# A change to a kernel

A Trainium2 kernel in raw Bass. Each change is traced through the code before it is run; then its result is given, and at the end why.

## The inputs

The reference program's inputs, by name, type and shape:

~~~text
x: float32 [64, 32, 512]
itok_B_8_3872: int32 [64]
L0_cond_log_dt: float32 [32]
L0_cond_C: float32 [32, 64, 2]
L0_cond_log_A_real: float32 [32, 64]
L0_cond_A_imag: float32 [32, 64]
L0_cond_D: float32 [32]
L0_ffn_w_gate: float32 [1376, 512]
L0_ffn_w_up: float32 [1376, 512]
L0_ffn_w_down: float32 [512, 1376]
L0_ffn_s_gate: float32 [1]
L0_ffn_s_up: float32 [1]
L0_ffn_s_down: float32 [1]
~~~

## The kernel

This version passes the check below.

~~~python
from contextlib import ExitStack
import concourse.bass as bass
from concourse import mybir
P = 128
ALU = mybir.AluOpType
ACT = mybir.ActivationFunctionType
AX = mybir.AxisListType
BF16 = mybir.dt.bfloat16
F32 = mybir.dt.float32
I32 = mybir.dt.int32
ROUND = 1.5 * 2.0 ** 23
EPS = 1e-5
SQRT7 = 7.0 ** 0.5
LOG2E = 1.4426950408889634
LN2_HI, LN2_LO = 0.693145751953125, 1.42860677e-06
TWO_PI = (6.28125, 0.0019352436065673828, 6.3618434e-08)
HALF_PI = 1.5707963267948966
def adaln_ffn(nc, x, length, log_dt, C, log_A_real, A_imag, Dskip,
              w_gate, w_up, w_down, s_gate, s_up, s_down, out):
    B, H, L = x.shape
    N = log_A_real.shape[1]
    I = w_gate.shape[0]
    assert B * 2 == P and L == 4 * P and N * 2 == P and w_gate.shape[1] == L
    T = B * H // P
    KB = L // P
    IB = -(-I // P)
    IR = I - (IB - 1) * P
    HG = H // 2
    JB = 32
    JA = L // JB
    CH = [(0, 416), (416, 512), (928, I - 928)]
    NC = len(CH)
    IG = -(-IB // 2)
    SPLIT = 6
    IT_SPLIT = 6
    k_back = nc.dram_tensor("k_back", [H, L + P], F32, kind="Internal")
    with ExitStack() as ctx:
        def sb(name, shape, dt=F32):
            return ctx.enter_context(nc.sbuf_tensor(name, shape, dt))
        def psum(name):
            return ctx.enter_context(nc.psum_tensor(name, [P, 512], F32))
        def sem(name):
            return ctx.enter_context(nc.semaphore(name))
        gate_ps = [psum("gate_ps0"), psum("gate_ps1")]
        up_ps = [psum("up_ps0"), psum("up_ps1")]
        tr_act_ps = psum("tr_act_ps")
        tr_dve_ps = psum("tr_dve_ps")
        conv_ps = psum("conv_ps")
        down_ps = psum("down_ps")
        wt_ps = [up_ps[0], up_ps[1], gate_ps[0], gate_ps[1]]
        DOWN_ACT, DOWN_DVE = (0, 2, 4, 5), (1, 3)
        def down_bank(g):
            return conv_ps if g in DOWN_DVE else down_ps
        ident = sb("ident", [P, P])
        ident_bf = sb("ident_bf", [P, P], BF16)
        averaging = sb("averaging", [P, P])
        zeros = sb("zeros", [HG, P])
        round_col = sb("round_col", [P, 1])
        unround_col = sb("unround_col", [P, 1])
        steps = sb("steps", [P, L])
        par_in = sb("par_in", [HG, 5, 2, N])
        c_in = sb("c_in", [HG, 2, N, 2])
        ldt_in = sb("ldt_in", [HG, 2])
        par = sb("par", [P, 5, HG])
        ex = sb("ex", [P, 2, HG])
        ek = sb("ek", [P, 2 * HG])
        er = sb("er", [P, 2 * HG])
        eq = sb("eq", [P, 2 * HG])
        ei = sb("ei", [P, 2 * HG], I32)
        es = sb("es", [P, 2 * HG], I32)
        em = sb("em", [P, 2 * HG])
        avec = sb("avec", [P, 2, HG])
        inv_a2 = sb("inv_a2", [P, 3, HG])
        dta = sb("dta", [P, 2, 2, HG])
        tk = sb("tk", [P, 2 * HG])
        tr = sb("tr", [P, 2 * HG])
        trig = sb("trig", [P, 2, 2 * HG])
        tz = sb("tz", [P, 2, 2 * HG])
        tq = sb("tq", [P, 2, 2 * HG])
        tw = sb("tw", [P, 2 * HG])
        cs = sb("cs", [P, 2, HG])
        c1 = sb("c1", [P, 2, HG])
        c2 = sb("c2", [P, 2, HG])
        f = sb("f", [P, 2, 2 * HG, JB + 1])
        ka = sb("ka", [P, 2, HG, JA])
        kb1 = sb("kb1", [P, HG, JB])
        d_sel = sb("d_sel", [P, JA])
        d_row = sb("d_row", [P, HG, JB])
        d_in = sb("d_in", [P, HG])
        k_sb = sb("k_sb", [3 * 32, HG, JB])
        raw = [sb("raw_gate", [P, IB, L]), sb("raw_up", [P, IB, L]), sb("raw_down", [P, KB, I])]
        tern = [sb("tern_gate", [P, IB, L], BF16), sb("tern_up", [P, IB, L], BF16),
                sb("tern_down", [P, KB, I], BF16)]
        gate_t = sb("gate_t", [P, KB, I], BF16)
        up_t = sb("up_t", [P, KB, I], BF16)
        down_t = sb("down_t", [P, IB, L], BF16)
        wsum = sb("wsum", [P, 3, 2])
        weps = sb("weps", [P, 3])
        winv = sb("winv", [P, 3])
        scl = sb("scl", [P, 3])
        wscale = sb("wscale", [P, 3])
        wscale_dn = sb("wscale_dn", [P, 1])
        len_i = sb("len_i", [P, 1], I32)
        lens = sb("lens", [P, 1])
        x_in = [sb(f"x_in{p}", [P, L]) for p in range(2)]
        x_res = [sb(f"x_res{p}", [P, L]) for p in range(2)]
        toep = [sb(f"toep{p}", [P, 2, L]) for p in range(2)]
        x_t = sb("x_t", [P, KB, P])
        y = sb("y", [P, L])
        y_r = sb("y_r", [P, L])
        y_q = sb("y_q", [P, L], BF16)
        ysum = [sb(f"ysum{p}", [P, 1]) for p in range(2)]
        ybe = sb("ybe", [P, 1])
        yinv = sb("yinv", [P, 1])
        yscale = sb("yscale", [P, 1])
        beta = [sb(f"beta{p}", [P, 1]) for p in range(2)]
        gu_scale = [sb(f"gu_scale{p}", [P, 2]) for p in range(2)]
        q_t = [sb(f"q_t{p}", [P, KB, P], BF16) for p in range(2)]
        g2 = [sb(f"g2_{p}", [P, 512]) for p in range(2)]
        inter = sb("inter", [P, I])
        imax = sb("imax", [P, NC])
        gamma = sb("gamma", [P, 1])
        gam127 = sb("gam127", [P, 1])
        iscale = sb("iscale", [P, 1])
        oscale = [sb(f"oscale{p}", [P, 1]) for p in range(2)]
        inter_q = sb("inter_q", [P, I], BF16)
        i_t = sb("i_t", [P, IB, P], BF16)
        o_sb = [sb(f"o_sb{p}", [P, L]) for p in range(2)]
        pt = [inter[:, i * HG * JB // 2:(i + 1) * HG * JB // 2] for i in range(4)]
        steps_i = o_sb[0][:].bitcast(I32)
        par_loaded = sem("par_loaded")
        d_loaded = sem("d_loaded")
        rest_loaded = sem("rest_loaded")
        w_loaded = [[sem(f"w_loaded{m}{i}") for i in range(2)] for m in range(3)]
        x_loaded = [sem(f"x_loaded{p}") for p in range(2)]
        res_loaded = [sem(f"res_loaded{p}") for p in range(2)]
        toep_loaded = [sem(f"toep_loaded{p}") for p in range(2)]
        stored = [sem(f"stored{p}") for p in range(2)]
        k_zeroed = sem("k_zeroed")
        k_stored = [sem(f"k_stored{i}") for i in range(3)]
        pool_step = sem("pool_step")
        cs_inputs = sem("cs_inputs")
        cs_ready = sem("cs_ready")
        pool_consts = sem("pool_consts")
        dve_consts = sem("dve_consts")
        dve_step = sem("dve_step")
        zeros_ready = sem("zeros_ready")
        par_packed = sem("par_packed")
        ident_ready = sem("ident_ready")
        par_turned = sem("par_turned")
        par_copied = sem("par_copied")
        tables_ready = sem("tables_ready")
        k_summed = sem("k_summed")
        k_ready = sem("k_ready")
        w_summed = sem("w_summed")
        w_mean_ps = sem("w_mean_ps")
        winv_ready = sem("winv_ready")
        w_rounded = sem("w_rounded")
        w_tern = [[sem(f"w_tern{m}{i}") for i in range(2)] for m in range(3)]
        w_turned = sem("w_turned")
        w_copied = sem("w_copied")
        down_turned = sem("down_turned")
        down_act_copied = sem("down_act_copied")
        down_dve_copied = sem("down_dve_copied")
        xt_turned = sem("xt_turned")
        xt_copied = sem("xt_copied")
        conv_done = sem("conv_done")
        y_masked = sem("y_masked")
        y_summed = sem("y_summed")
        yscale_ready = sem("yscale_ready")
        y_rounded = sem("y_rounded")
        y_quant = sem("y_quant")
        q_turned = sem("q_turned")
        q_copied = sem("q_copied")
        gu_done = sem("gu_done")
        relu_done = sem("relu_done")
        g2_ready = sem("g2_ready")
        inter_ready = sem("inter_ready")
        inter_quant = sem("inter_quant")
        last_quant = sem("last_quant")
        it_turned = sem("it_turned")
        it_act_copied = sem("it_act_copied")
        it_dve_copied = sem("it_dve_copied")
        down_done = sem("down_done")
        out_ready = sem("out_ready")
        def wait(eng, s, v):
            if not isinstance(v, int) or v > 0:
                eng.wait_ge(s, v)
        def weight_part(m, i):
            first, n = (SPLIT * P, I) if m == 2 else (SPLIT, IB)
            cut = slice(0, first) if i == 0 else slice(first, n)
            return (slice(None), slice(None), cut) if m == 2 else (slice(None), cut, slice(None))
        def in_dram(t, tile, half):
            return t[:, bass.ds(2 * tile + half, 1), :].rearrange("b h s -> b (h s)")
        def half_rows(half):
            return slice(half * B, (half + 1) * B)
        LOOP0, LOOP1 = 2, T - 2
        def iterations(eng, body, last=T):
            for m in range(LOOP0):
                body(m, m // 2, m % 2, m)
            with eng.Fori(LOOP0 // 2, LOOP1 // 2) as i:
                for p in range(2):
                    body(2 * i + p, i, p, None)
            for m in range(LOOP1, last + 1):
                body(m, m // 2, m % 2, m)
        def down_blocks(g):
            c, bank = 2 * g, down_bank(g)[:].bitcast(BF16)
            if c < IB - 1:
                return down_t[:, c:c + 2, :], bank.rearrange("p (c o) -> p c o", c=2)
            return down_t[0:IR, c, :], bank[0:IR, 0:L]
        PAR_LOADS, REST_LOADS = 5, 5
        K_EARLY = 4
        K_PARTS = [(0, 0, K_EARLY), (0, K_EARLY, HG), (1, 0, HG)]
        block = ctx.enter_context(nc.Block())
        @block.sync
        def _(sp):
            for dst, src in (
                (par_in[:, 0], log_A_real.rearrange("(g h) n -> h g n", g=2)),
                (par_in[:, 1], A_imag.rearrange("(g h) n -> h g n", g=2)),
                (c_in[:].rearrange("h g n c -> h g (n c)"), C.rearrange("(g h) n c -> h g (n c)", g=2)),
            ):
                sp.dma_start(dst, src).then_inc(par_loaded, 16)
            def load_x(tile, p):
                for half in range(2):
                    sp.dma_start(x_in[p][half_rows(half), :], in_dram(x, tile, half)).then_inc(x_loaded[p], 16)
            def load_inner(m, w):
                full = w[0:(IB - 1) * P, :].rearrange("(c p) k -> p c k", p=P)
                sp.dma_start(raw[m][:, 0:SPLIT, :], full[:, 0:SPLIT, :]).then_inc(w_loaded[m][0], 16)
                sp.dma_start(raw[m][:, SPLIT:IB - 1, :], full[:, SPLIT:, :]).then_inc(w_loaded[m][1], 16)
                sp.dma_start(raw[m][0:IR, IB - 1, :], w[(IB - 1) * P:I, :]).then_inc(w_loaded[m][1], 16)
            load_inner(0, w_gate)
            load_inner(1, w_up)
            load_x(0, 0)
            load_x(1, 1)
            down_rows = w_down.rearrange("(c p) i -> p c i", p=P)
            for i in range(2):
                s = weight_part(2, i)
                sp.dma_start(raw[2][s], down_rows[s]).then_inc(w_loaded[2][i], 16)
            sp.wait_ge(zeros_ready, 1)
            for g in range(2):
                heads = k_back.ap()[g * HG:(g + 1) * HG]
                sp.dma_start(heads[:, L:L + P], zeros[:]).then_inc(k_zeroed, 16)
            def load_toep(tile, p):
                src = bass.AP(k_back, (2 * tile) * (L + P), [[1, P], [L + P, 2], [1, L]])
                sp.dma_start(toep[p][:], src).then_inc(toep_loaded[p], 16)
            def store_k(i):
                g, h0, h1 = K_PARTS[i]
                sp.wait_ge(k_ready, i + 1)
                dst = k_back.ap()[g * HG + h0:g * HG + h1, 0:L].rearrange("h (a b) -> a h b", b=JB)
                sp.dma_start(dst, k_sb[32 * i:32 * i + JA, h0:h1, :]).then_inc(k_stored[i], 16)
            store_k(0)
            sp.wait_ge(k_zeroed, 32)
            sp.wait_ge(k_stored[0], 16)
            load_toep(0, 0)
            load_toep(1, 1)
            store_k(1)
            store_k(2)
            sp.wait_ge(k_stored[1], 16)
            sp.wait_ge(k_stored[2], 16)
            def body(m, j, p, k):
                n = m + 2
                if k is None or k < T - 2:
                    sp.wait_ge(xt_turned, n - 1)
                    load_x(n, p)
                    sp.wait_ge(conv_done, n - 1)
                    load_toep(n, p)
                if k is None or k >= 2:
                    sp.wait_ge(out_ready, m - 1)
                    for half in range(2):
                        sp.dma_start(in_dram(out, m - 2, half), o_sb[p][half_rows(half), :]).then_inc(stored[p], 16)
                if k is None or k < T:
                    for half in range(2):
                        sp.dma_start(x_res[p][half_rows(half), :], in_dram(x, m, half)).then_inc(res_loaded[p], 16)
            iterations(sp, body, T + 1)
            for p in range(2):
                sp.wait_ge(stored[p], 32 * (T // 2))
        @block.gpsimd
        def _(pool):
            nc.gpsimd.memset(ident[:], 0.0).then_inc(pool_consts, 1)
            nc.gpsimd.iota(steps_i, pattern=[[1, L]], base=0, channel_multiplier=0).then_inc(pool_consts, 1)
            pool.wait_ge(pool_consts, 1)
            nc.gpsimd.affine_select(out=ident[:], in_=ident[:], compare_op=ALU.not_equal, fill=1.0, base=0,
                                    pattern=[[-1, P]], channel_multiplier=1).then_inc(pool_consts, 1)
            for dst, src in (
                (len_i[0:B], length.rearrange("(b a) -> b a", a=1)),
                (len_i[B:P], length.rearrange("(b a) -> b a", a=1)),
                (scl[:, 0:1], bass.AP(s_gate.tensor, 0, [[0, P], [1, 1]])),
                (scl[:, 1:2], bass.AP(s_up.tensor, 0, [[0, P], [1, 1]])),
                (scl[:, 2:3], bass.AP(s_down.tensor, 0, [[0, P], [1, 1]])),
            ):
                pool.dma_start(dst, src).then_inc(rest_loaded, 16)
            def weight_round(m, i):
                pool.wait_ge(winv_ready, m + 1)
                s = weight_part(m, i)
                nc.gpsimd.tensor_scalar(raw[m][s], raw[m][s], winv[:, m:m + 1], ROUND,
                                        ALU.mult, ALU.add).then_inc(w_rounded, 1)
            steps_done = [0]
            def step(ins):
                ins.then_inc(pool_step, 1)
                steps_done[0] += 1
                pool.wait_ge(pool_step, steps_done[0])
            def both(a):
                return a.broadcast_to([P, 2, HG])
            tt = nc.gpsimd.tensor_tensor
            pool.wait_ge(cs_inputs, 1)
            w = f[:, :, 0:HG, 1]
            tt(c1[:], w, both(par[:, 2:3]), ALU.mult)
            step(tt(c2[:], w, both(par[:, 3:4]), ALU.mult))
            tt(cs[:, 0], c1[:, 0], c2[:, 1], ALU.subtract)
            step(tt(cs[:, 1], c1[:, 1], c2[:, 0], ALU.add))
            tt(c1[:], cs[:], both(avec[:, 0:1]), ALU.mult)
            step(tt(c2[:], cs[:], both(avec[:, 1:2]), ALU.mult))
            tt(cs[:, 0], c1[:, 0], c2[:, 1], ALU.add)
            step(tt(cs[:, 1], c1[:, 1], c2[:, 0], ALU.subtract))
            tt(cs[:], cs[:], both(inv_a2[:, 2:3]), ALU.mult).then_inc(cs_ready, 1)
            for m in range(2):
                for i in range(2):
                    weight_round(m, i)
            weight_round(2, 0)
            pool.wait_ge(w_rounded, 5)
            s = weight_part(2, 0)
            nc.gpsimd.tensor_scalar(tern[2][s], raw[2][s], 1.0, -ROUND, ALU.mult, ALU.add).then_inc(w_tern[2][0], 1)
        @block.tensor
        def _(pe):
            pe.wait_ge(pool_consts, 3)
            pe.wait_ge(par_packed, 1)
            for i in range(5):
                mm = pe.transpose(tr_act_ps[:, i * HG:(i + 1) * HG],
                                  par_in[:, i].rearrange("h g n -> h (g n)"), ident[0:HG, 0:HG])
            mm.then_inc(par_turned, 1)
            def mean(m):
                pe.wait_ge(w_summed, 2 * (m + 1))
                wait(pe, winv_ready, m)
                for i in range(2):
                    mm = pe.matmul(down_ps[:, m:m + 1], averaging[:], wsum[:, m, i:i + 1],
                                   start=(i == 0), stop=(i == 1))
                mm.then_inc(w_mean_ps, 1)
            def xt(n, j, p):
                pe.wait_ge(x_loaded[p], 32 * (j + 1))
                wait(pe, xt_copied, n)
                wait(pe, it_act_copied, n - 2)
                for i in range(KB):
                    mm = pe.transpose(tr_act_ps[:, i * P:(i + 1) * P], x_in[p][:, i * P:(i + 1) * P], ident[:])
                mm.then_inc(xt_turned, 1)
            def conv(n, j, p):
                pe.wait_ge(xt_copied, n + 1)
                pe.wait_ge(toep_loaded[p], 16 * (j + 1))
                wait(pe, y_masked, n)
                for i in range(KB):
                    for half in range(2):
                        mm = pe.matmul(conv_ps[half * B:(half + 1) * B, 0:L - i * P],
                                       x_t[:, i, half * B:(half + 1) * B], toep[p][:, half, i * P:L],
                                       start=(i == 0), stop=(i == KB - 1))
                mm.then_inc(conv_done, 1)
            def qt(n):
                pe.wait_ge(y_quant, n + 1)
                wait(pe, q_copied, n)
                wait(pe, it_dve_copied, n - 1)
                for i in range(KB):
                    mm = pe.transpose(tr_dve_ps[:, i * P // 2:(i + 1) * P // 2].bitcast(BF16),
                                      y_q[:, i * P:(i + 1) * P], ident_bf[:])
                mm.then_inc(q_turned, 1)
            def turn_inner(m, g0, groups):
                for g in groups:
                    k = g0 + g
                    pe.wait_ge(w_tern[m][0 if 2 * g + 2 <= SPLIT else 1], 1)
                    wait(pe, w_copied, k - 3)
                    bank = wt_ps[k % 4][:].bitcast(BF16).rearrange("p (k c) -> p k c", k=KB)
                    for c in range(2 * g, min(2 * g + 2, IB)):
                        r = P if c < IB - 1 else IR
                        o = (c - 2 * g) * P
                        for i in range(KB):
                            mm = pe.transpose(bank[:, i, o:o + r], tern[m][0:r, c, i * P:(i + 1) * P],
                                              ident_bf[0:r, 0:r])
                    mm.then_inc(w_turned, 1)
            def turn_down(g):
                pe.wait_ge(w_tern[2][0 if 2 * g + 2 <= SPLIT else 1], 1)
                if g in DOWN_DVE:
                    pe.wait_ge(y_masked, 2)
                    wait(pe, down_dve_copied, DOWN_DVE.index(g))
                else:
                    wait(pe, down_act_copied, DOWN_ACT.index(g))
                bank = down_bank(g)[:].bitcast(BF16).rearrange("p (c o) -> p c o", c=2)
                for c in range(2 * g, min(2 * g + 2, IB)):
                    r = P if c < IB - 1 else IR
                    for i in range(KB):
                        mm = pe.transpose(bank[0:r, c - 2 * g, i * P:(i + 1) * P],
                                          tern[2][:, i, c * P:c * P + r], ident_bf[:])
                mm.then_inc(down_turned, 1)
            def keep_clock(n):
                for _ in range(n):
                    pe.matmul(conv_ps[:], ident_bf[:], steps[:, 0:L // 2].bitcast(BF16), start=True, stop=True)
            mean(0)
            pe.wait_ge(ident_ready, 1)
            pe.wait_ge(par_copied, 1)
            xt(0, 0, 0)
            mean(1)
            keep_clock(5)
            turn_inner(0, 0, range(3))
            pe.wait_ge(tables_ready, 1)
            def k_head(i, h):
                g = K_PARTS[i][0]
                one, rows_g = slice(g * N, g * N + 1), slice(g * N, (g + 1) * N)
                dst = tr_dve_ps[32 * i:32 * i + JA, h * JB:(h + 1) * JB]
                pe.matmul(dst, d_sel[one, :], d_row[one, h], start=True, stop=False)
                pe.matmul(dst, ka[rows_g, 0, h], kb1[rows_g, h], start=False, stop=False)
                return pe.matmul(dst, ka[rows_g, 1, h], f[rows_g, 1, h, 0:JB], start=False, stop=True)
            for h in range(K_EARLY):
                mm = k_head(0, h)
            mm.then_inc(k_summed, 1)
            for h in range(HG):
                k_head(2, h)
                if h >= K_EARLY:
                    mm = k_head(1, h)
            mm.then_inc(k_summed, 1)
            turn_inner(0, 0, range(3, IG))
            keep_clock(3)
            turn_inner(1, IG, range(0, 2))
            keep_clock(3)
            conv(0, 0, 0)
            mean(2)
            xt(1, 0, 1)
            turn_inner(1, IG, range(2, IG))
            conv(1, 0, 1)
            pe.wait_ge(k_ready, 3)
            qt(0)
            pe.wait_ge(w_copied, 2 * IG)
            def products(m, p, c):
                c0, cn = CH[c]
                bank = (NC * p + c) % 2
                pe.wait_ge(q_copied, m + 1)
                wait(pe, relu_done, NC * m + c - 1)
                wait(pe, inter_ready, NC * m + c - 1)
                for i in range(KB):
                    pe.matmul(gate_ps[bank][:, 0:cn], q_t[p][:, i, :], gate_t[:, i, c0:c0 + cn],
                              start=(i == 0), stop=(i == KB - 1))
                    mm = pe.matmul(up_ps[bank][:, 0:cn], q_t[p][:, i, :], up_t[:, i, c0:c0 + cn],
                                   start=(i == 0), stop=(i == KB - 1))
                mm.then_inc(gu_done, 1)
            def turn_inter(m, k):
                if k == T:
                    pe.wait_ge(y_masked, T)
                    keep_clock(8)
                    pe.wait_ge(last_quant, 1)
                else:
                    pe.wait_ge(inter_quant, m)
                pe.wait_ge(xt_copied, m + 2 if k is None else min(k + 2, T))
                for c in range(IT_SPLIT):
                    mm = pe.transpose(tr_act_ps[:, c * P // 2:(c + 1) * P // 2].bitcast(BF16),
                                      inter_q[:, c * P:(c + 1) * P], ident_bf[:])
                mm.then_inc(it_turned, 1)
                if k == T:
                    pe.wait_ge(inter_quant, m)
                pe.wait_ge(q_copied, m + 1 if k is None else min(k + 1, T))
                for c in range(IT_SPLIT, IB):
                    r = P if c < IB - 1 else IR
                    o = (c - IT_SPLIT) * P // 2
                    mm = pe.transpose(tr_dve_ps[0:r, o:o + P // 2].bitcast(BF16),
                                      inter_q[:, c * P:c * P + r], ident_bf[:])
                mm.then_inc(it_turned, 1)
            def down(m, k):
                pe.wait_ge(it_act_copied, m)
                if k == 1:
                    pe.wait_ge(down_act_copied, len(DOWN_ACT))
                    pe.wait_ge(down_dve_copied, len(DOWN_DVE))
                wait(pe, out_ready, m - 1)
                for c in range(IB):
                    if c == IT_SPLIT:
                        pe.wait_ge(it_dve_copied, m)
                    r = P if c < IB - 1 else IR
                    mm = pe.matmul(down_ps[:], i_t[0:r, c, :], down_t[0:r, c, :],
                                   start=(c == 0), stop=(c == IB - 1))
                mm.then_inc(down_done, 1)
            def body(m, j, p, k):
                if k is None or k < T:
                    products(m, p, 0)
                if k is None or k >= 1:
                    turn_inter(m, k)
                if k == 0:
                    turn_down(0)
                if k is None or k < T:
                    products(m, p, 1)
                    if k == 0:
                        turn_down(1)
                    products(m, p, 2)
                    if k == 0:
                        turn_down(2)
                if k is None or k < T - 2:
                    xt(m + 2, j + 1, p)
                if k == 0:
                    turn_down(3)
                if k is None or k >= 1:
                    down(m, k)
                if k is None or k < T - 1:
                    qt(m + 1)
                if k == 0:
                    turn_down(4)
                    pe.wait_ge(down_dve_copied, 2)
                if k is None or k < T - 2:
                    conv(m + 2, j + 1, p)
                if k == 0:
                    turn_down(5)
            iterations(pe, body)
        @block.scalar
        def _(act):
            def part(tensors, m, i):
                return tensors[m][weight_part(m, i)]
            def weight_sum(m, i):
                act.wait_ge(w_loaded[m][i], 16 if m == 2 or i == 0 else 32)
                nc.scalar.activation(part(tern, m, i), part(raw, m, i), ACT.Abs,
                                     accum_out=wsum[:, m, i:i + 1]).then_inc(w_summed, 1)
            def weight_tern(m, i):
                act.wait_ge(w_rounded, 2 * m + i + 1)
                nc.scalar.activation(part(tern, m, i), part(raw, m, i), ACT.Sign,
                                     bias=unround_col[:]).then_inc(w_tern[m][i], 1)
            def down_copy(g):
                act.wait_ge(down_turned, g + 1)
                dst, src = down_blocks(g)
                nc.scalar.activation(dst, src, ACT.Sign).then_inc(down_act_copied, 1)
            def xt_copy(n):
                act.wait_ge(xt_turned, n + 1)
                nc.scalar.copy(x_t[:].rearrange("p k t -> p (k t)"), tr_act_ps[:]).then_inc(xt_copied, 1)
            def y_sum(n, p):
                act.wait_ge(y_masked, n + 1)
                nc.scalar.activation(y_r[:], y[:], ACT.Abs, accum_out=ysum[p][:]).then_inc(y_summed, 1)
            def y_round(n):
                act.wait_ge(yscale_ready, n + 1)
                nc.scalar.activation(y_r[:], y[:], ACT.Identity, bias=round_col[:],
                                     scale=yscale[:]).then_inc(y_rounded, 1)
            for g in range(2):
                act.dma_start(ldt_in[:, g:g + 1],
                              log_dt[g * HG:(g + 1) * HG].rearrange("(h a) -> h a", a=1)).then_inc(par_loaded, 16)
            for g in range(2):
                act.dma_start(d_in[g * N:g * N + 1],
                              Dskip[g * HG:(g + 1) * HG].rearrange("(a h) -> a h", a=1)).then_inc(d_loaded, 16)
            act.wait_ge(dve_consts, 1)
            weight_sum(0, 0)
            weight_sum(0, 1)
            weight_sum(1, 0)
            weight_sum(1, 1)
            weight_tern(0, 0)
            weight_tern(0, 1)
            xt_copy(0)
            weight_tern(1, 0)
            weight_sum(2, 0)
            weight_sum(2, 1)
            xt_copy(1)
            y_sum(0, 0)
            y_round(0)
            def body(m, j, p, k):
                def relu_square(c):
                    cn = CH[c][1]
                    bank = (NC * p + c) % 2
                    act.wait_ge(gu_done, NC * m + c + 1)
                    wait(act, inter_ready, NC * m + c - 1)
                    nc.scalar.activation(g2[bank][:, 0:cn], gate_ps[bank][:, 0:cn], ACT.Relu,
                                         scale=gu_scale[p][:, 0:1]).then_inc(relu_done, 1)
                    act.wait_ge(relu_done, NC * m + c + 1)
                    nc.scalar.activation(g2[bank][:, 0:cn], g2[bank][:, 0:cn],
                                         ACT.Square).then_inc(g2_ready, 1)
                if k == 1:
                    down_copy(5)
                if k is None or k < T:
                    act.wait_ge(yscale_ready, m + 1)
                    relu_square(0)
                if k is None or k < T - 1:
                    y_sum(m + 1, 1 - p)
                if k == 0:
                    down_copy(0)
                if k is None or k >= 1:
                    act.wait_ge(it_turned, 2 * m - 1)
                    nc.scalar.copy(i_t[:, 0:IT_SPLIT, :].rearrange("p c t -> p (c t)"),
                                   tr_act_ps[:, 0:IT_SPLIT * P // 2].bitcast(BF16)).then_inc(it_act_copied, 1)
                if k is None or k < T:
                    relu_square(1)
                if k is None or k < T - 1:
                    y_round(m + 1)
                if k is None or k < T:
                    relu_square(2)
                if k == 0:
                    down_copy(2)
                if k is None or k < T - 2:
                    xt_copy(m + 2)
                if k == 0:
                    down_copy(4)
            iterations(act, body)
        @block.vector
        def _(dve):
            v = nc.vector
            count = [0]
            def mark(ins):
                ins.then_inc(dve_step, 1)
                count[0] += 1
                return count[0]
            def after(n):
                dve.wait_ge(dve_step, n)
            def step(ins):
                after(mark(ins))
            v.memset(f[:, :, :, 0], 0.0)
            v.memset(round_col[:], ROUND)
            v.memset(unround_col[:], -ROUND)
            for m in range(2):
                v.memset(raw[m][IR:P, IB - 1, :], 0.0)
            v.memset(averaging[:], 1.0 / (I * L)).then_inc(dve_consts, 1)
            v.memset(zeros[:], 0.0).then_inc(zeros_ready, 1)
            v.memset(d_sel[:, 0:JA - 1], 0.0)
            v.memset(d_sel[:, JA - 1:JA], 1.0)
            v.memset(d_row[:], 0.0)
            dve.wait_ge(pool_consts, 3)
            v.tensor_copy(steps[:], steps_i)
            v.tensor_copy(ident_bf[:], ident[:]).then_inc(ident_ready, 1)
            dve.wait_ge(par_loaded, 16 * PAR_LOADS)
            v.tensor_copy(par_in[:, 2], c_in[:, :, :, 0])
            v.tensor_copy(par_in[:, 3], c_in[:, :, :, 1])
            v.tensor_copy(par_in[:, 4], ldt_in[:].rearrange("h (g a) -> h g a", a=1).broadcast_to([HG, 2, N])
                          ).then_inc(par_packed, 1)
            dve.wait_ge(par_turned, 1)
            v.tensor_copy(par[:].rearrange("p i h -> p (i h)"), tr_act_ps[:, 0:5 * HG]).then_inc(par_copied, 1)
            dve.wait_ge(par_copied, 1)
            FACT = [1.0]
            for d in range(1, 8):
                FACT.append(FACT[-1] * d)
            arg = par[:, 0:5:4]
            two = [t[:].rearrange("p (i h) -> p i h", i=2) for t in (ek, er, eq, ei, es)]
            k, r, q, i, s = two
            step(v.tensor_scalar(k, arg, LOG2E, ROUND, ALU.mult, ALU.add))
            step(v.tensor_scalar(k, k, ROUND, -127.0, ALU.subtract, ALU.max))
            step(v.scalar_tensor_tensor(out=r, in0=k, scalar=-LN2_HI, in1=arg, op0=ALU.mult, op1=ALU.add))
            n = mark(v.scalar_tensor_tensor(out=r, in0=k, scalar=-LN2_LO, in1=r, op0=ALU.mult, op1=ALU.add))
            ni = mark(v.tensor_scalar(i, k, 128.0, 127.0, ALU.min, ALU.add))
            after(n)
            n = mark(v.tensor_scalar(q, r, 1.0 / FACT[7], None, ALU.mult))
            after(ni)
            v.tensor_scalar(s, i, 23, None, ALU.logical_shift_left)
            for d in range(6, 0, -1):
                after(n)
                n = mark(v.scalar_tensor_tensor(out=q, in0=q, scalar=1.0 / FACT[d], in1=r,
                                                op0=ALU.add, op1=ALU.mult))
            after(n)
            step(v.scalar_tensor_tensor(out=ex[:], in0=q, scalar=1.0, in1=s.bitcast(F32),
                                        op0=ALU.add, op1=ALU.mult))
            v.tensor_scalar(avec[:, 0], ex[:, 0], -1.0, None, ALU.mult)
            v.tensor_copy(avec[:, 1], par[:, 1])
            v.scalar_tensor_tensor(out=dta[:, 0, 0], in0=ex[:, 0], scalar=-1.0, in1=ex[:, 1],
                                   op0=ALU.mult, op1=ALU.mult)
            v.tensor_tensor(dta[:, 1, 0], par[:, 1], ex[:, 1], ALU.mult)
            v.scalar_tensor_tensor(out=dta[:, 0, 1], in0=ex[:, 0], scalar=-float(JB), in1=ex[:, 1],
                                   op0=ALU.mult, op1=ALU.mult)
            step(v.scalar_tensor_tensor(out=dta[:, 1, 1], in0=par[:, 1], scalar=float(JB), in1=ex[:, 1],
                                        op0=ALU.mult, op1=ALU.mult))
            re, im = (dta[:, i].rearrange("p t h -> p (t h)") for i in range(2))
            half, rest = trig[:, 0], trig[:, 1]
            e = mark(v.tensor_scalar(ek[:], re, LOG2E, ROUND, ALU.mult, ALU.add))
            t = mark(v.tensor_scalar(tk[:], im, 0.15915494309189535, ROUND, ALU.mult, ALU.add))
            after(e)
            e = mark(v.tensor_scalar(ek[:], ek[:], ROUND, -127.0, ALU.subtract, ALU.max))
            after(t)
            t = mark(v.tensor_scalar(tk[:], tk[:], ROUND, None, ALU.subtract))
            after(e)
            e = mark(v.scalar_tensor_tensor(out=er[:], in0=ek[:], scalar=-LN2_HI, in1=re, op0=ALU.mult, op1=ALU.add))
            after(t)
            t = mark(v.scalar_tensor_tensor(out=tr[:], in0=tk[:], scalar=-TWO_PI[0], in1=im,
                                            op0=ALU.mult, op1=ALU.add))
            after(e)
            e = mark(v.scalar_tensor_tensor(out=er[:], in0=ek[:], scalar=-LN2_LO, in1=er[:],
                                            op0=ALU.mult, op1=ALU.add))
            after(t)
            t = mark(v.scalar_tensor_tensor(out=tr[:], in0=tk[:], scalar=-TWO_PI[1], in1=tr[:],
                                            op0=ALU.mult, op1=ALU.add))
            ni = mark(v.tensor_scalar(ei[:], ek[:], 128.0, 127.0, ALU.min, ALU.add))
            after(t)
            t = mark(v.scalar_tensor_tensor(out=tr[:], in0=tk[:], scalar=-TWO_PI[2], in1=tr[:],
                                            op0=ALU.mult, op1=ALU.add))
            e = mark(v.tensor_scalar(eq[:], er[:], 1.0 / FACT[7], None, ALU.mult))
            after(t)
            t = mark(v.tensor_scalar(half, tr[:], 0.5, None, ALU.mult))
            v.tensor_scalar(es[:], ei[:], 23, None, ALU.logical_shift_left)
            after(t)
            t = mark(v.scalar_tensor_tensor(out=rest, in0=half, scalar=-1.0, in1=half, op0=ALU.mult, op1=ALU.min))
            e = mark(v.scalar_tensor_tensor(out=eq[:], in0=eq[:], scalar=1.0 / FACT[6], in1=er[:],
                                            op0=ALU.add, op1=ALU.mult))
            after(t)
            t = mark(v.tensor_scalar(rest, rest, HALF_PI, None, ALU.add))
            after(e)
            e = mark(v.scalar_tensor_tensor(out=eq[:], in0=eq[:], scalar=1.0 / FACT[5], in1=er[:],
                                            op0=ALU.add, op1=ALU.mult))
            after(t)
            t = mark(v.tensor_tensor(tz[:], trig[:], trig[:], ALU.mult))
            coef = [1.0]
            for d in range(1, 8):
                coef.append(-coef[-1] / ((2 * d) * (2 * d + 1)))
            after(e)
            e = mark(v.scalar_tensor_tensor(out=eq[:], in0=eq[:], scalar=1.0 / FACT[4], in1=er[:],
                                            op0=ALU.add, op1=ALU.mult))
            after(t)
            t = mark(v.tensor_scalar(tq[:], tz[:], coef[7], None, ALU.mult))
            for d in range(6, 0, -1):
                if d > 3:
                    after(e)
                    e = mark(v.scalar_tensor_tensor(out=eq[:], in0=eq[:], scalar=1.0 / FACT[d - 3], in1=er[:],
                                                    op0=ALU.add, op1=ALU.mult))
                elif d == 3:
                    after(e)
                    e = mark(v.tensor_scalar(em[:], es[:].bitcast(F32), -1.0, None, ALU.add))
                    mark(v.tensor_tensor(eq[:], eq[:], es[:].bitcast(F32), ALU.mult))
                    e = mark(v.tensor_tensor(inv_a2[:, 0:2], avec[:], avec[:], ALU.mult))
                elif d == 2:
                    after(e)
                    v.tensor_tensor(em[:], em[:], eq[:], ALU.add)
                    e = mark(v.tensor_tensor(inv_a2[:, 2], inv_a2[:, 0], inv_a2[:, 1], ALU.add))
                else:
                    after(e)
                    e = mark(v.tensor_scalar(inv_a2[:, 2], inv_a2[:, 2], 0.5, None, ALU.mult))
                after(t)
                t = mark(v.scalar_tensor_tensor(out=tq[:], in0=tq[:], scalar=coef[d], in1=tz[:],
                                                op0=ALU.add, op1=ALU.mult))
            after(e)
            v.reciprocal(inv_a2[:, 2], inv_a2[:, 2])
            after(t)
            step(v.scalar_tensor_tensor(out=trig[:], in0=tq[:], scalar=1.0, in1=trig[:], op0=ALU.add, op1=ALU.mult))
            v.scalar_tensor_tensor(out=tz[:, 0], in0=trig[:, 0], scalar=-2.0, in1=trig[:, 0],
                                   op0=ALU.mult, op1=ALU.mult)
            step(v.scalar_tensor_tensor(out=tz[:, 1], in0=trig[:, 0], scalar=2.0, in1=trig[:, 1],
                                        op0=ALU.mult, op1=ALU.mult))
            step(v.scalar_tensor_tensor(out=tw[:], in0=tz[:, 0], scalar=1.0, in1=em[:], op0=ALU.add, op1=ALU.mult))
            v.tensor_tensor(f[:, 0, :, 1], tw[:], tz[:, 0], ALU.add)
            v.scalar_tensor_tensor(out=f[:, 1, :, 1], in0=em[:], scalar=1.0, in1=tz[:, 1],
                                   op0=ALU.add, op1=ALU.mult).then_inc(cs_inputs, 1)
            dve.wait_ge(cs_inputs, 1)
            def double(k, n, heads):
                fr, fi = f[:, 0, 0:heads, 1:n + 1], f[:, 1, 0:heads, 1:n + 1]
                gr, gi = (f[:, c, 0:heads, k:k + 1].broadcast_to([P, heads, n]) for c in range(2))
                ts = [t[:, 0:heads * n].rearrange("p (h j) -> p h j", h=heads) for t in pt]
                v.scalar_tensor_tensor(out=ts[0], in0=fr, scalar=1.0, in1=gr, op0=ALU.add, op1=ALU.mult)
                v.tensor_tensor(ts[1], fi, gi, ALU.mult)
                v.scalar_tensor_tensor(out=ts[2], in0=fr, scalar=1.0, in1=gi, op0=ALU.add, op1=ALU.mult)
                n1 = mark(v.scalar_tensor_tensor(out=ts[3], in0=gr, scalar=1.0, in1=fi, op0=ALU.add, op1=ALU.mult))
                after(n1)
                n2 = mark(v.tensor_tensor(ts[0], ts[0], ts[1], ALU.subtract))
                v.tensor_tensor(f[:, 1, 0:heads, k + 1:k + n + 1], ts[2], ts[3], ALU.add)
                after(n2)
                step(v.tensor_tensor(f[:, 0, 0:heads, k + 1:k + n + 1], ts[0], fr, ALU.add))
            def weight_mean(m):
                dve.wait_ge(w_mean_ps, m + 1)
                v.tensor_copy(wscale[:, m:m + 1], down_ps[:, m:m + 1])
                step(v.tensor_scalar(weps[:, m:m + 1], down_ps[:, m:m + 1], EPS, None, ALU.add))
                v.reciprocal(winv[:, m:m + 1], weps[:, m:m + 1]).then_inc(winv_ready, 1)
            k = 1
            while k < JB:
                double(k, k, 2 * HG if k < JA else HG)
                k *= 2
                if k == 8:
                    weight_mean(0)
                if k == JB:
                    weight_mean(1)
            dve.wait_ge(cs_ready, 1)
            csr, csi = (cs[:, c].rearrange("p (h a) -> p h a", a=1).broadcast_to([P, HG, JA]) for c in range(2))
            ar, ai = f[:, 0, HG:2 * HG, 0:JA], f[:, 1, HG:2 * HG, 0:JA]
            ts = [t.rearrange("p (h a) -> p h a", h=HG) for t in pt]
            v.scalar_tensor_tensor(out=ts[0], in0=ar, scalar=1.0, in1=csr, op0=ALU.add, op1=ALU.mult)
            v.tensor_tensor(ts[1], ai, csi, ALU.mult)
            v.scalar_tensor_tensor(out=ts[2], in0=ar, scalar=1.0, in1=csi, op0=ALU.add, op1=ALU.mult)
            v.tensor_tensor(ts[3], ai, csr, ALU.mult)
            dve.wait_ge(d_loaded, 32)
            for g in range(2):
                v.tensor_copy(d_row[g * N:g * N + 1, :, 0], d_in[g * N:g * N + 1, :])
            step(v.tensor_scalar(kb1[:], f[:, 0, 0:HG, 0:JB], 1.0, None, ALU.add))
            v.tensor_tensor(ka[:, 0, :, ::-1], ts[0], ts[1], ALU.subtract)
            v.scalar_tensor_tensor(out=ka[:, 1, :, ::-1], in0=ts[2], scalar=-1.0, in1=ts[3],
                                   op0=ALU.mult, op1=ALU.subtract).then_inc(tables_ready, 1)
            def weight_copy(m, g):
                k = m * IG + g
                dve.wait_ge(w_turned, k + 1)
                c0, c1 = 2 * g * P, min((2 * g + 2) * P, I)
                bank = wt_ps[k % 4][:].bitcast(BF16).rearrange("p (k c) -> p k c", k=KB)
                v.tensor_scalar((gate_t, up_t)[m][:, :, c0:c1], bank[:, :, 0:c1 - c0], 1.0, None,
                                ALU.min).then_inc(w_copied, 1)
            def down_copy(g):
                dve.wait_ge(down_turned, g + 1)
                dst, src = down_blocks(g)
                v.tensor_scalar(dst, src, -1.0, 1.0, ALU.max, ALU.min).then_inc(down_dve_copied, 1)
            def y_mask(n):
                dve.wait_ge(conv_done, n + 1)
                v.scalar_tensor_tensor(out=y[:], in0=steps[:], scalar=lens[:], in1=conv_ps[:, ::-1],
                                       op0=ALU.is_lt, op1=ALU.mult).then_inc(y_masked, 1)
            def y_scale(n, p, step):
                dve.wait_ge(y_summed, n + 1)
                v.tensor_scalar(beta[p][:], ysum[p][:], 1.0 / L, None, ALU.mult)
                step(v.tensor_scalar(ybe[:], ysum[p][:], 1.0 / L, EPS, ALU.mult, ALU.add))
                step(v.reciprocal(yinv[:], ybe[:]))
                v.tensor_scalar(gu_scale[p][:], wscale[:, 0:2], beta[p][:], None, ALU.mult)
                v.tensor_scalar(yscale[:], yinv[:], SQRT7, None, ALU.mult).then_inc(yscale_ready, 1)
            def y_quantise(n):
                dve.wait_ge(y_rounded, n + 1)
                v.tensor_scalar(y_q[:], y_r[:], ROUND, -8.0, ALU.subtract, ALU.max).then_inc(y_quant, 1)
            def q_copy(n, p):
                dve.wait_ge(q_turned, n + 1)
                v.tensor_scalar(q_t[p][:].rearrange("p k t -> p (k t)"), tr_dve_ps[:, 0:L // 2].bitcast(BF16),
                                7.0, None, ALU.min).then_inc(q_copied, 1)
            def k_copy(i):
                g, h0, h1 = K_PARTS[i]
                dve.wait_ge(k_summed, min(i, 1) + 1)
                rows_i = slice(32 * i, 32 * i + JA)
                bank = tr_dve_ps[rows_i, :].rearrange("a (h b) -> a h b", b=JB)
                v.tensor_copy(k_sb[rows_i, h0:h1, :], bank[:, h0:h1, ::-1]).then_inc(k_ready, 1)
            weight_copy(0, 0)
            weight_copy(0, 1)
            k_copy(0)
            weight_copy(0, 2)
            dve.wait_ge(rest_loaded, 16 * REST_LOADS)
            v.tensor_copy(lens[:], len_i[:])
            step(v.tensor_tensor(wscale[:, 0:2], wscale[:, 0:2], scl[:, 0:2], ALU.mult))
            k_copy(1)
            k_copy(2)
            dve.wait_ge(w_rounded, 4)
            s = weight_part(1, 1)
            v.tensor_scalar(tern[1][s], raw[1][s], ROUND, -1.0, ALU.subtract, ALU.max).then_inc(w_tern[1][1], 1)
            for g in range(3, IG):
                weight_copy(0, g)
            for g in range(2):
                weight_copy(1, g)
            y_mask(0)
            weight_mean(2)
            dve.wait_ge(winv_ready, 3)
            v.scalar_tensor_tensor(out=wscale_dn[:], in0=wscale[:, 2:3], scalar=1.0 / 127.0,
                                   in1=scl[:, 2:3], op0=ALU.mult, op1=ALU.mult)
            weight_copy(1, 2)
            y_scale(0, 0, step)
            weight_copy(1, 3)
            weight_copy(1, 4)
            y_quantise(0)
            weight_copy(1, 5)
            q_copy(0, 0)
            y_mask(1)
            s = weight_part(2, 1)
            step(v.tensor_scalar(raw[2][s], raw[2][s], winv[:, 2:3], ROUND, ALU.mult, ALU.add))
            v.tensor_scalar(tern[2][s], raw[2][s], ROUND, None, ALU.subtract).then_inc(w_tern[2][1], 1)
            STEPS = 7
            BEFORE = [count[0]]
            def body(m, j, p, k):
                done = [0]
                def step(ins):
                    ins.then_inc(dve_step, 1)
                    done[0] += 1
                    dve.wait_ge(dve_step, BEFORE[0] + done[0] if k is not None
                                else BEFORE[0] + STEPS * (m - LOOP0) + done[0])
                def gated(c):
                    c0, cn = CH[c]
                    bank = (NC * p + c) % 2
                    dve.wait_ge(g2_ready, NC * m + c + 1)
                    v.scalar_tensor_tensor(out=inter[:, c0:c0 + cn], in0=up_ps[bank][:, 0:cn],
                                           scalar=gu_scale[p][:, 1:2], in1=g2[bank][:, 0:cn],
                                           op0=ALU.mult, op1=ALU.mult).then_inc(inter_ready, 1)
                    dve.wait_ge(inter_ready, NC * m + c + 1)
                    return v.tensor_reduce(imax[:, c:c + 1], inter[:, c0:c0 + cn], AX.X, ALU.max,
                                           apply_absolute_value=True)
                if k is None or 1 <= k < T:
                    dve.wait_ge(inter_quant, m)
                if k is None or k < T:
                    gated(0)
                if k is None or k < T - 1:
                    y_scale(m + 1, 1 - p, step)
                if k is None or k >= 1:
                    dve.wait_ge(it_turned, 2 * m)
                    nb = IB - 1 - IT_SPLIT
                    v.tensor_copy(i_t[:, IT_SPLIT:IB - 1, :].rearrange("p c t -> p (c t)"),
                                  tr_dve_ps[:, 0:nb * P // 2].bitcast(BF16))
                    v.tensor_copy(i_t[0:IR, IB - 1, :], tr_dve_ps[0:IR, nb * P // 2:(nb + 1) * P // 2].bitcast(BF16)
                                  ).then_inc(it_dve_copied, 1)
                if k is None or k < T:
                    gated(1)
                if k == 0:
                    down_copy(1)
                if k is None or k < T - 1:
                    y_quantise(m + 1)
                if k == 0:
                    down_copy(3)
                if k is None or k < T:
                    step(gated(2))
                if k is None or k < T - 1:
                    q_copy(m + 1, 1 - p)
                if k is None or k < T:
                    step(v.tensor_reduce(gamma[:], imax[:], AX.X, ALU.max))
                    v.tensor_scalar(oscale[p][:], gamma[:], wscale_dn[:], None, ALU.mult)
                    step(v.tensor_scalar(gam127[:], gamma[:], EPS, 1.0 / 127.0, ALU.add, ALU.mult))
                    step(v.reciprocal(iscale[:], gam127[:]))
                    if k != T - 1:
                        step(v.tensor_scalar(inter[:], inter[:], iscale[:], ROUND, ALU.mult, ALU.add))
                        v.tensor_scalar(inter_q[:], inter[:], ROUND, None, ALU.subtract).then_inc(inter_quant, 1)
                    else:
                        for cut, ready in ((slice(0, IT_SPLIT * P), last_quant), (slice(IT_SPLIT * P, I), inter_quant)):
                            step(v.tensor_scalar(inter[:, cut], inter[:, cut], iscale[:], ROUND, ALU.mult, ALU.add))
                            v.tensor_scalar(inter_q[:, cut], inter[:, cut], ROUND, None,
                                            ALU.subtract).then_inc(ready, 1)
                if k is None or k >= 1:
                    dve.wait_ge(down_done, m)
                    before = (m - 1) // 2 if k is not None else (j - 1 + p)
                    dve.wait_ge(res_loaded[1 - p], 32 * (before + 1))
                    if k is None or before > 0:
                        dve.wait_ge(stored[1 - p], 32 * before)
                    v.scalar_tensor_tensor(out=o_sb[1 - p][:], in0=down_ps[:], scalar=oscale[1 - p][:],
                                           in1=x_res[1 - p][:], op0=ALU.mult, op1=ALU.add).then_inc(out_ready, 1)
                if k is None or k < T - 2:
                    y_mask(m + 2)
                if k is not None:
                    BEFORE[0] += done[0]
                else:
                    assert done[0] == STEPS, done
                    if p == 1:
                        BEFORE[0] += STEPS * (LOOP1 - LOOP0)
            iterations(dve, body)
_INS = ['x', 'itok_B_8_3872', 'L0_cond_log_dt', 'L0_cond_C', 'L0_cond_log_A_real', 'L0_cond_A_imag', 'L0_cond_D',
        'L0_ffn_w_gate', 'L0_ffn_w_up', 'L0_ffn_w_down', 'L0_ffn_s_gate', 'L0_ffn_s_up', 'L0_ffn_s_down']
_OUTS = [((64, 32, 512), 'float32')]
def kernel(**inputs):
    import numpy as _np
    import concourse.bacc as _bacc
    from concourse import mybir as _mybir
    from concourse.bass_utils import run_bass_kernel_spmd as _run
    nc = _bacc.Bacc("TRN2", target_bir_lowering=False, num_devices=1)
    arrays, args = {}, []
    for name in _INS:
        a = _np.ascontiguousarray(inputs[name])
        arrays[f"in_{name}_dram"] = a
        args.append(nc.dram_tensor(f"in_{name}_dram", a.shape, _mybir.dt.from_np(a.dtype), kind="ExternalInput").ap())
    for i, (shape, dtype) in enumerate(_OUTS):
        dt = _mybir.dt.from_np(_np.dtype(dtype))
        args.append(nc.dram_tensor(f"out_{i}_dram", shape, dt, kind="ExternalOutput").ap())
    adaln_ffn(nc, *args)
    r = _run(nc, [arrays], core_ids=[0])
    return r.results[0]["out_0_dram"]
~~~

## The check

Each version is built for the chip and then run in the instruction-level simulator with its race detector on. The run must end, and the outputs must be finite and agree with the reference within bounds. A version can fail by a data race, a semaphore race, a deadlock, NaN or inf, wrong values, a read of memory that it has not written, or a refusal by the build. The simulator fills memory that was never written with NaN and refuses most reads of bytes that still belong to an earlier tile.

## Change 1, to the kernel above

~~~diff
--- before.py
+++ after.py
@@ -264,16 +264,10 @@
                     load_x(n, p)
                     sp.wait_ge(conv_done, n - 1)
                     load_toep(n, p)
-                if k is None or k >= 2:
-                    sp.wait_ge(out_ready, m - 1)
-                    for half in range(2):
-                        sp.dma_start(in_dram(out, m - 2, half), o_sb[p][half_rows(half), :]).then_inc(stored[p], 16)
                 if k is None or k < T:
                     for half in range(2):
                         sp.dma_start(x_res[p][half_rows(half), :], in_dram(x, m, half)).then_inc(res_loaded[p], 16)
-            iterations(sp, body, T + 1)
-            for p in range(2):
-                sp.wait_ge(stored[p], 32 * (T // 2))
+            iterations(sp, body, T - 1)
         @block.gpsimd
         def _(pool):
             nc.gpsimd.memset(ident[:], 0.0).then_inc(pool_consts, 1)
@@ -320,6 +314,14 @@
             pool.wait_ge(w_rounded, 5)
             s = weight_part(2, 0)
             nc.gpsimd.tensor_scalar(tern[2][s], raw[2][s], 1.0, -ROUND, ALU.mult, ALU.add).then_inc(w_tern[2][0], 1)
+            def body(m, j, p, k):
+                if k is None or k >= 2:
+                    pool.wait_ge(out_ready, m - 1)
+                    for half in range(2):
+                        pool.dma_start(in_dram(out, m - 2, half), o_sb[p][half_rows(half), :]).then_inc(stored[p], 16)
+            iterations(pool, body, T + 1)
+            for p in range(2):
+                pool.wait_ge(stored[p], 32 * (T // 2))
         @block.tensor
         def _(pe):
             pe.wait_ge(pool_consts, 3)
~~~

### Trace

1. Hunks, in diff order.
 - SP `body`: the `out_ready` wait of `m - 1` and the two output stores from `o_sb[p]` (incrementing `stored[p]`) go. The `x_res[p]` loads on `res_loaded[p]` stay.
 - SP tail: `iterations(sp, body, T + 1)` becomes `T - 1`, and the final `stored` waits go.
 - Pool: a new `body` with the same `out_ready` wait and stores, `iterations(pool, body, T + 1)`, and the final `stored` waits.

2. Trip counts. B=64 and H=32 give T=16, LOOP0=2 and LOOP1=14. SP runs m=0,1, then the loop for m=2..13, then `range(14, 16)`, so 14 and 15. Every `x_res` load for m=0..15 is still issued. Pool runs m=0..17 and stores at m=2..17, tiles 0..15. The SP trips that vanish, 16 and 17, held only stores.

3. Are the new Pool stores ordered after their producer? Tile 0: Pool at m=2 waits `out_ready` >= 1, and DVE increments `out_ready` when it writes `o_sb[0]`. A middle trip, m=9: >= 8, tile 7, `o_sb[1]`. Last, m=17: >= 16, tile 15, `o_sb[1]`. DVE reuses a slot only after `dve.wait_ge(stored[1 - p], 32 * before)`; for tile 2, before=1, so 32, which is both halves of tile 0. Each final count is 32*8=256. Source and output are F32 and sit in SBUF and DRAM, so a GpSimd-issued copy needs neither cast nor transpose. This path closes.

4. Does Pool's earlier work block the stores in a circle? Its last setup wait is `pool.wait_ge(w_rounded, 5)`, met by its own five rounds, which depend on `winv_ready`; DVE produces that from `w_mean_ps`. None of those needs an output store. The `iota` into `steps_i`, which aliases `o_sb[0]`, is read by DVE before DVE writes tile 0 there. No cycle appears.

5. What else did the removed `sp.wait_ge(out_ready, m - 1)` guard? Directly after it SP runs `sp.dma_start(x_res[p][half_rows(half), :], in_dram(x, m, half))`. Tile m overwrites tile m-2's slot. The reader of tile m-2 is DVE's `in1=x_res[1 - p][:]` in its body m-1, the instruction that increments `out_ready` to m-1. The wait therefore also protected that read.

6. Do the remaining SP waits cover it? At m=2, n=4: `xt_turned` >= 3 and `conv_done` >= 3. Both precede the tile 2 residual load.
 - `xt_turned` reaches 3 at `xt(2)` in PE body 0.
 - `conv_done` reaches 3 at `conv(2)`, also PE body 0, which waits for `xt_copied` 3, `toep_loaded[0]` 32 and `y_masked` 2.
 - Tile 0's output is made at the end of DVE body 1, after `down_done` >= 1, which comes from `down(1, 1)` in PE body 1.
 So the load into `x_res[0]` can be issued one PE body before DVE reads tile 0's residual. Nothing makes SP wait for that read.

7. A middle trip, m=8: SP waits `xt_turned` >= 9 and `conv_done` >= 9, with `conv(8)` in PE body 6. Tile 6's residual is read in DVE body 7 after `down_done` >= 7 from PE body 7. The same gap exists. At m=14 and 15 there is no wait at all before the loads; the last wait is body 13's `conv_done` >= 14, and tile 12's read needs `down_done` 13 from PE body 13, while `conv(13)` is in body 11.

8. Are the two DMA writes to the slot themselves ordered? SP never waits on `res_loaded`, and before the change the chain went through DVE's `res_loaded` wait and `out_ready`. That chain is gone. The Trainium skill's DMA page states that placing two DMAs on one queue does not order their data; the completion semaphore does. Tile 0's and tile 2's writes of `x_res[0]` are thus unordered too.

9. The semaphore side: DVE waits `res_loaded[0]` >= 32 for tile 0. With tile 2's two loads outstanding, 64 increments can be in play, so mixed increments could meet 32. This second fault surfaces at DVE's wait, while the overlapping write at m=2 is normally issued earlier.

10. Weighing: the stores, counts and `o_sb` reuse hold. The `x_res` overwrite has no ordering against the previous load or DVE's read, from tile 2 onward, on every schedule. Tile 2's data would probably replace tile 0's before use, giving wrong sums, but the detector should meet the unordered access first. The semaphore fault ranks next. The forecast is a data race on `x_res`.

Verdict before the run: it fails with a data race (chance of passing: 3 in 100).

### Result

The version failed with a data race.

~~~text
RaceCondition: Single-core race (core 0)
WRITE(x_res0) without proper synchronization with prior op WRITE(x_res0) that updates res_loaded0 to 16, but this WRITE only waited on res_loaded0 >= 0. Both are SDMA packets (numbered per (queue, engine) ring, over the whole run, in the order their producers registered them): prior is packets on HWDGE queue of SP (qSPDynamicHW) engines 0,1,2,3,4,5,6,7,8,9,10,11,12,13,14,15 (#25 on engine 0); current is packets on HWDGE queue of SP (qSPDynamicHW) engines 0,1,2,3,4,5,6,7,8,9,10,11,12,13,14,15 (#35 on engine 0): same ring (engine 0), but no packet from #25 up to (not including) #35 carries DMB o [cut]
Prior Instruction I-87 :  SP DMACopy out=[dt.float32@x_res0_set:[[512, 64], [1, 512]]] in=[dt.float32@in_x_dram_set:[[16384, 64], [1, 512]]] queue=qSPDynamicHW mode=Copy oob_is_err=True cce_op=AluOpType.bypass single_packet=False ant_dge_precooked=False  update:S[res_loaded0]+=16
Current Instruction I-134 :  SP DMACopy out=[dt.float32@x_res0_set:[[512, 64], [1, 512]], R64[SP_bcreg0_lo:SP_bcreg0_hi]] in=[dt.float32@in_x_dram_set:R[SP_tmp_132][[16384, 64], [1, 512]], R64[SP_bcreg0_lo:SP_bcreg0_hi]] queue=qSPDynamicHW mode=Copy oob_is_err=True cce_op=AluOpType.bypass single_packet=False ant_dge_precooked=False  update:S[res_loaded0]+=16
~~~

## Trying a fix

Steps 5, 6 and 8 found it: I-87 is likely tile 0's load into `x_res0`, and I-134 tile 2's first load in the SP loop, with `res_loaded0 >= 0` as its only wait. The message is cut. SP needs its `out_ready` wait back before `x_res` loads; the stores stay on Pool.

~~~diff
--- before.py
+++ after.py
@@ -265,4 +265,6 @@
                     sp.wait_ge(conv_done, n - 1)
                     load_toep(n, p)
+                if k is None or k >= 2:
+                    sp.wait_ge(out_ready, m - 1)
                 if k is None or k < T:
                     for half in range(2):
~~~

At m=2 SP waits `out_ready` >= 1, which DVE raises after waiting `res_loaded[0]` >= 32 and reading tile 0's residual. At m=15 it waits for 14, tile 13. This orders the overwrite, the old reader and the semaphore increments. The wait stood at this place before, so no new circle arises. The remaining risk lies in Pool's dynamic stores, whose counts and slot reuse close through `stored` at 32 per tile. Chance of passing: 90 in 100.

The patched version passed the check.

The run passed, so the order is restored; the patched version was not run on a chip. "As its only wait" is false: `res_loaded0 >= 0` concerns that semaphore alone, while SP also waited for `xt_turned` and `conv_done`. The patch cures the fault and keeps the stores on Pool, but SP still waits for DVE once in each trip from m=2 on, so its later loads keep that dependence.

## Why change 1 failed

A DMA that overwrites a slot which an earlier DMA filled and a compute engine reads must be ordered after both the earlier load's full completion and the last read. The Trainium skill's DMA page gives the first half: sharing a queue does not order two writes. Before the change, `sp.wait_ge(out_ready, m - 1)`, placed ahead of the stores, supplied both to the loads behind them. A chip could be harmed: tile 2's rows can replace tile 0's before DVE adds them (not run).

The trace in hindsight. The forecast was right, and steps 5 to 8 decided it. One detail in step 5 is false: the `x_res` load did not come directly after the wait, since the two output stores stood between them, but the wait still guarded it. The recount agrees: T=16, m=8 waits for 9, body 13 waits for `conv_done` 14, and each `stored` ends at 256. The second fault, in step 9, was mixed `res_loaded` increments at a wait for 32; the message does not report it as a semaphore race. The patched version lacks it, because tile 2's loads follow DVE's wait for 32. The read-side overwrite of steps 5 to 7 is not named in the message, but the same wait closes it.

To carry over. When a store and its wait move to another queue, check which later instructions on the old queue relied on that wait, here a DMA reusing a buffer whose previous load and read only that semaphore covered.
